# A change to a kernel

A Trainium2 kernel in raw Bass. Each change is traced through the code before it is run; then its result is given, and at the end why.

## The inputs

From the reference program:

~~~python
kernel_name = 'mk_macaron_d1_jaxref_r8_92c561'
_drawn_inputs = setup_inputs
def setup_inputs(seed: int=0):
    np.random.seed(seed)
    _w = jnp.asarray
    def _L0_attn_setup():
        import jax, jax.numpy as jnp
        import numpy as np
        B, L, D_INNER, N_STATE, DT_RANK = (2, 128, 256, 16, 64)
        key = jax.random.key(seed)
        k0, k1, k2, k3 = jax.random.split(key, 4)
        x = jax.random.normal(k0, (B, L, D_INNER), dtype=jnp.float32)
        W_x = jax.random.normal(k1, (DT_RANK + 2 * N_STATE, D_INNER), dtype=jnp.float32) * 0.02
        W_dt = jax.random.uniform(k2, (D_INNER, DT_RANK), minval=-0.1, maxval=0.1, dtype=jnp.float32)
        inv_dt_min = float(np.log(np.expm1(0.001)))
        inv_dt_max = float(np.log(np.expm1(0.1)))
        b_dt = jax.random.uniform(k3, (D_INNER,), minval=inv_dt_min, maxval=inv_dt_max, dtype=jnp.float32)
        A_log = jnp.log(jnp.broadcast_to(jnp.arange(1, N_STATE + 1, dtype=jnp.float32), (D_INNER, N_STATE)))
        D = jnp.ones((D_INNER,), dtype=jnp.float32)
        return {'x': x, 'W_x': W_x, 'W_dt': W_dt, 'b_dt': b_dt, 'A_log': A_log, 'D': D}
    _L0_attn_in = _L0_attn_setup()
    def _L0_ffn_setup():
        import jax, jax.numpy as jnp
        import numpy as np
        SEQ, BS, D, F, E = (128, 2, 256, 256, 8)
        key = jax.random.key(seed)
        ks = jax.random.split(key, 8)
        s = 0.02
        return {'hidden_states': jax.random.normal(ks[0], (SEQ, BS, D), jnp.float32), 'router_w': jax.random.normal(ks[1], (D, E), jnp.float32) * s, 'gate_w': jax.random.normal(ks[2], (E, D, F), jnp.float32) * s, 'up_w': jax.random.normal(ks[3], (E, D, F), jnp.float32) * s, 'down_w': jax.random.normal(ks[4], (E, F, D), jnp.float32) * s, 'shared_gate_w': jax.random.normal(ks[5], (D, F), jnp.float32) * s, 'shared_up_w': jax.random.normal(ks[6], (D, F), jnp.float32) * s, 'shared_down_w': jax.random.normal(ks[7], (F, D), jnp.float32) * s}
    _L0_ffn_in = _L0_ffn_setup()
    _d = {'L0_attn_x': _L0_attn_in['x'], 'L0_attn_W_x': _L0_attn_in['W_x'], 'L0_attn_W_dt': _L0_attn_in['W_dt'], 'L0_attn_b_dt': _L0_attn_in['b_dt'], 'L0_attn_A_log': _L0_attn_in['A_log'], 'L0_attn_D': _L0_attn_in['D'], 'L0_ffn_router_w': _L0_ffn_in['router_w'], 'L0_ffn_gate_w': _L0_ffn_in['gate_w'], 'L0_ffn_up_w': _L0_ffn_in['up_w'], 'L0_ffn_down_w': _L0_ffn_in['down_w'], 'L0_ffn_shared_gate_w': _L0_ffn_in['shared_gate_w'], 'L0_ffn_shared_up_w': _L0_ffn_in['shared_up_w'], 'L0_ffn_shared_down_w': _L0_ffn_in['shared_down_w']}
    _x0 = _d['L0_attn_x']
    _d['L0_attn_x'] = jax.random.normal(jax.random.fold_in(jax.random.key(seed), 1), (4, 512, 256), dtype=_x0.dtype)
    del _x0
    return _d
def setup_inputs(seed=0):
    import zlib
    import numpy as np
    out = dict(_drawn_inputs(seed))
    spreads = {'L0_attn_D': (1.0, 0.2)}
    factors = {'L0_attn_W_x': 4.722,
     'L0_attn_W_dt': 8.0,
     'L0_attn_b_dt': 7.197,
     'L0_attn_A_log': 6.79,
     'L0_ffn_router_w': 8.0,
     'L0_ffn_gate_w': 8.0,
     'L0_ffn_up_w': 8.0,
     'L0_ffn_down_w': 8.0,
     'L0_ffn_shared_gate_w': 4.54,
     'L0_ffn_shared_up_w': 4.483,
     'L0_ffn_shared_down_w': 4.482}
    for name, (base, spread) in spreads.items():
        noise = np.random.default_rng([zlib.crc32(name.encode()), seed]).standard_normal(out[name].shape)
        drawn = base * np.exp(spread * noise) if base else spread * noise
        out[name] = jnp.asarray(drawn.astype(out[name].dtype))
    for name, factor in factors.items():
        out[name] = (out[name] * factor).astype(out[name].dtype)
    return out
~~~

## The kernel

This version passes the check below. Parts that the changes do not touch are left out, as marked.

~~~python
from contextlib import ExitStack
import concourse.bass as bass
from concourse import mybir
ALU = mybir.AluOpType
ACT = mybir.ActivationFunctionType
AX = mybir.AxisListType
F32 = mybir.dt.float32
BF16 = mybir.dt.bfloat16
I32 = mybir.dt.int32
U32 = mybir.dt.uint32
P = 128
LN_EPS = 1e-5
def macaron_kernel(nc, x, w_xT, w_dtT, b_dt, a_log, d_skip, router_w, gate_w, up_w, down_w,
                   sh_gate_w, sh_up_w, sh_down_w, out):
    BATCH, L, D = x.shape
    E, _, F = gate_w.shape
    R = w_dtT.shape[0]
    N = a_log.shape[1]
    KC = D // P
    LT = L // P
    GT = BATCH * LT
    TOK = GT * P
    RUNS = 2
    NR = GT + E - 1
    WIDE = (D, 2 * D)
    XR = 7
    AHEAD = 3
    RING = 4
    TURNS = 3
    STATES = BATCH * N
    DIAGONAL = (2, 5, 6, 7)
    BY_DVE = (((2, 2, LT, 1, 1, LT, LT, LT, 0, 0, 0, 1, 0, 0, 0, 0),) + ((1, 1, LT, 0, 0, LT, LT, LT, 0, 0, 0, 1, 0, 0, 0, 0),) * 2
              + ((1, 1, 2, 1, 1, 1, 1, 0, 1, 1, 1, 0, 1, 1, 1, 1),))
    ROUTES = (2, 8, 13)
    SINGLE = ((5, 7, 8, 9), (4, 5, 6, 7))
    DRAINS = (10, 16, 19)
    SHARED = E
    assert D == F == KC * P and L == 512 and GT == 16 and E == 8 and NR == 23 and N == 16
    x_rows = x.rearrange("b l d -> (b l) d").rearrange("(t p) d -> p t d", p=P)
    rows = [nc.dram_tensor(f"rows{r}", [TOK, WIDE[r]], F32, kind="Internal").ap() for r in range(RUNS)]
    row_tiles = [t.rearrange("(t p) w -> p t w", p=P) for t in rows]
    pairs = rows[1].rearrange("t (h d) -> (t h) d", h=2)
    token_out = nc.dram_tensor("token_out", [TOK, D], F32, kind="Internal").ap()
    c_dram = nc.dram_tensor("c_dram", [BATCH, N, L], F32, kind="Internal").ap()
    out_flat = out.rearrange("b l d -> (b l) d")
    token_out_tiles = token_out.rearrange("(t p) d -> p t d", p=P)
    with ExitStack() as ctx:
        def sb(name, shape, dt=F32):
            return ctx.enter_context(nc.sbuf_tensor(name, shape, dt))
        def sem(name):
            return ctx.enter_context(nc.semaphore(name))
# ... lines 52 to 67 left out
        before = sb("before", [P, P], BF16)
# ... lines 69 to 128 left out
        pair = [ctx.enter_context(nc.psum_tensor(f"bank{2 * i}", [P, 2, 512], F32)) for i in range(4)]
        bank = [pair[i // 2][:, i % 2, :] for i in range(8)]
        H = bank[0:2]
        T, Y = bank[2], bank[3]
        YA = bank[6:8]
        YS = bank[4:6]
        DBX = (pair[0], pair[2])
        YR = (Y, YS[0])
        SEQ = [b[:, 0:2 * NR].rearrange("p (c j) -> p c j", c=2) for b in (YA[0], T)]
        B_T = Y[:, 0:BATCH * LT * N].rearrange("p (b i n) -> p b i n", b=BATCH, i=LT)
        LG = [b.rearrange("p (i e) -> p i e", e=E) for b in (YS[0][:, 0:GT * E], Y[:, 256:256 + GT * E])]
        RANKS = (YS[1][:, 0:E * GT], Y[:, 0:E * GT])
        COUNTS = (YS[1][:, E * GT:2 * E * GT], Y[:, E * GT:2 * E * GT])
# ... lines 142 to 174 left out
        c_in = [sem(f"c_in{u}") for u in range(RING)]
        sc_da, sc_act, sc_dve, sc_dbx, sc_h, sc_g, sc_tp, sc_x = (
            sem(f"sc_{s}") for s in ("da", "act", "dve", "dbx", "h", "g", "tp", "x"))
        sc_last = sem("sc_last")
        def pj_bank(b, k):
            return H[k] if b == 0 else T
        def rest_bank(b, k):
            return YA[k] if b == 0 else T
        def turn_bank(c, q):
            return ((T, Y), (T, Y if q < 2 else T), (T, T))[c][q % 2]
        def shared_banks(r, b, fo):
            return (H[0], H[1]) if fo == 0 else (YS[0], YS[1]) if r == 1 else (YA[0], YA[1]) if b in (0, 3) else (T, Y)
        def hidden_rows(r, b):
            return sg_h if (r, b) == (0, 3) else sh_h[:, b % 2]
        def shared_out(r, q):
            return YA[q % 2] if r == 1 or q // 2 == 1 else YS[q % 2]
        def states_by(engine, s):
            return sum(engine in (("dve",) if v else ()) + (("act",) if v < LT else ()) for v in sum(BY_DVE, ())[0:s])
        def by_diagonal(s):
            return s // N < BATCH - 1 and s % N in DIAGONAL
        def half(h):
            return slice(h * L // 2, (h + 1) * L // 2)
        def last_one(s):
            return s == STATES - 1
        def seq(b):
            return slice((b % 2) * L, (b % 2 + 1) * L)
        block = ctx.enter_context(nc.Block())
        def uses(u):
            return len(range(u, NR, 4))
        def xr_uses(u):
            return len(range(u, NR, XR))
        @block.sync
        def _(sp):
            def rows_of(b):
                return slice(b * LT, (b + 1) * LT)
# ... lines 210 to 227 left out
            def xn_rows(r):
                for b in range(BATCH):
                    if b < BATCH - 1:
                        sp.wait_ge(rt_act, (GT - LT) * r + LT * (b + 1))
                    else:
                        sp.wait_ge(rt_pool, LT * (r + 1))
                    sp.dma_start(row_tiles[r][:, rows_of(b), 0:D], xn[:, rows_of(b), :]).then_inc(xn_out, 16)
            def rest_rows(b):
                sp.wait_ge(sh_x, GT // 2 + LT // 2 * (b + 1))
                sp.dma_start(row_tiles[1][:, rows_of(b), D:], x_sb[:, rows_of(b), :]).then_inc(rest_out, 16)
            def rows_out(b):
                sp.wait_ge(pj_copy, b + 1)
                sp.dma_start(c_dram[b], proj[R + N:]).then_inc(c_rows, 16)
            def c_load(s):
                if s % N == 0:
                    sp.wait_ge(c_rows, 16 * (s // N + 1))
                if s >= RING:
                    sp.wait_ge(sc_g, s - RING + 1)
                sp.dma_start(c_sb[:, s % RING, :], c_dram[s // N, s % N:s % N + 1, :].to_broadcast([P, L])).then_inc(c_in[s % RING], 16)
# ... lines 247 to 265 left out
        def _(pool):
            chain = [0]
            def link(ins):
                chain[0] += 1
                ins.then_inc(pool_chain, 1)
                pool.wait_ge(pool_chain, chain[0])
# ... lines 272 to 289 left out
            def rstd_of(c, b):
                tiles = slice(b * LT, (b + 1) * LT)
                pool.wait_ge(ln_stats, BATCH * c + b + 1)
                link(nc.gpsimd.tensor_scalar(var_eps[:, tiles], mv[:, tiles, 1], 1.0, LN_EPS, ALU.mult, ALU.add))
                nc.gpsimd.tensor_tensor(rstd[:, tiles], var_eps[:, tiles], neg_half[:], ALU.pow).then_inc(ln_rstd, 1)
            def normalise(c, b, only=None):
                pool.wait_ge(ln_rstd, BATCH * c + b + 1)
                for i in range(LT * b, LT * (b + 1)) if only is None else (LT * b + only,):
                    nc.gpsimd.tensor_scalar(xn[:, i], x_sb[:, i, :], mv[:, i, 0:1], rstd[:, i:i + 1],
                                            ALU.subtract, ALU.mult).then_inc(ln_xn, 1)
            def experts(r):
# ... lines 301 to 307 left out
                def gather_half(j, h, done):
                    nc.gpsimd.indirect_dma_start(
                        out=xr[:, j, h * D:(h + 1) * D], out_offset=None, in_=pairs,
                        in_offset=bass.IndirectOffsetOnAxis(ap=row_pair[:, h, j:j + 1], axis=0),
                        bounds_check=2 * TOK - 1, oob_is_err=False).then_inc(done[j], 16)
# ... lines 313 to 315 left out
                if r == 0:
# ... lines 317 to 319 left out
                    for j in range(XR):
                        gather(j)
                else:
                    pool.wait_ge(rt_pair, 1)
                    pool.wait_ge(xn_out, 16 * BATCH * 2)
# ... lines 325 to 343 left out
            def combine(b):
                if b == 1:
                    pool.wait_ge(sh_x, LT)
                pool.wait_ge(back_in[b], 16)
                tiles = slice(LT * b, LT * (b + 1))
                nc.gpsimd.tensor_tensor(x_sb[:, tiles], xn[:, tiles], x_sb[:, tiles], ALU.add).then_inc(back_x[b], 1)
            def scan(b):
                for n in range(N):
# ... lines 352 to 362 left out
                    if b == 0 and n in SINGLE[0]:
                        normalise(1, BATCH - 1, SINGLE[0].index(n))
                    if b > 0 and n == (3 if b < BATCH - 1 else 2):
                        rstd_of(2, b - 1)
                    if 0 < b < BATCH - 1 and n in SINGLE[1]:
# ... lines 368 to 388 left out
        def _(act):
            def ln_copy(c, q):
                act.wait_ge(ln_tp, (GT // 2) * c + q + 1)
                src = turn_bank(c, q).rearrange("p (i k t) -> p i k t", i=2, k=KC)
                dst = xnT[:, :, 2 * q * P:(2 * q + 2) * P].rearrange("p k (i t) -> p i k t", i=2)
                nc.scalar.activation(dst, src, ACT.Copy).then_inc(ln_xnT, 1)
            def ln_copies(c, b):
                for q in range(2 * b, 2 * b + 2):
                    ln_copy(c, q)
# ... lines 398 to 410 left out
                def tanh(j):
                    act.wait_ge(ff_gu, NR * r + j + 1)
                    if r > 0 or j >= 2:
                        act.wait_ge(ff_mul, NR * r + j - 1)
                    nc.scalar.activation(th[:, j % 2], H[j % 2][:, 0:F], ACT.Tanh, scale=0.5).then_inc(ff_tanh, 1)
                def copy(j):
                    act.wait_ge(ff_tp, NR * r + j + 1)
                    nc.scalar.activation(tt[:, j % 2, 0:KC], T[:, 0:KC * P].rearrange("p (a t) -> p a t", t=P),
                                         ACT.Copy).then_inc(ff_tpc, 1)
# ... lines 420 to 430 left out
            def scale(r, b):
                act.wait_ge(rt_score, r + 1)
                for i in range(LT * b, LT * (b + 1)):
                    nc.scalar.activation(xn[:, i], xn[:, i], ACT.Copy, scale=score[:, 2, i:i + 1]).then_inc(rt_act, 1)
            def route(r):
                act.wait_ge(rt_top, r + 1)
                nc.scalar.activation(score[:, 0], top[:], ACT.Exp, scale=-1.0).then_inc(rt_exp, 1)
            def project_copy(b):
                act.wait_ge(pj_all, b + 1)
                if b > 0:
                    act.wait_ge(c_rows, 16 * b)
                    act.wait_ge(pj_bt, b)
                nc.scalar.activation(proj, pj_bank(b, 0)[0:R + 2 * N, :], ACT.Copy).then_inc(pj_copy, 1)
            def project_abs(b, k):
                act.wait_ge(pj_z, KC * b + k + 1)
                if b > 0:
                    act.wait_ge(pj_rest, KC * b)
                nc.scalar.activation(w_exp[:, k], pj_bank(b, k), ACT.Abs, bias=b_sb[:, k:k + 1]).then_inc(pj_abs, 1)
                if b > 0:
                    nc.scalar.activation(dt_sb[:, k, seq(b)], pj_bank(b, k), ACT.Relu, bias=b_sb[:, k:k + 1]).then_inc(pj_max, 1)
            def project_exp(b):
                act.wait_ge(pj_abs, KC * (b + 1))
                nc.scalar.activation(w_exp[:], w_exp[:], ACT.Exp, scale=-1.0).then_inc(pj_exp, 1)
            def project_ln(b):
                act.wait_ge(pj_exp, b + 2)
                act.wait_ge(pj_sum, KC * b)
                nc.scalar.activation(log_w, w_exp[:], ACT.Ln, bias=1.0).then_inc(pj_ln, 1)
            def first_exp(k):
                act.wait_ge(pj_abs, k + 1)
                nc.scalar.activation(w_exp[:, k], w_exp[:, k], ACT.Exp, scale=-1.0).then_inc(pj_exp, 1)
            def first_ln(h):
                act.wait_ge(pj_exp, KC)
                nc.scalar.activation(log_w[:, :, half(h)], w_exp[:, :, half(h)], ACT.Ln, bias=1.0).then_inc(pj_ln, 1)
            def first_relu(h):
                for k in range(KC):
                    step = nc.scalar.activation(dt_sb[:, k, half(h)], pj_bank(0, k)[:, half(h)], ACT.Relu, bias=b_sb[:, k:k + 1])
                step.then_inc(pj_max, 1)
            def decay(s):
                if s >= RING:
                    act.wait_ge(sc_h, s - RING + 1)
                for k in range(KC):
                    nc.scalar.activation(da[:, s % RING, k, 1:L], dt_sb[:, k, seq(s // N)][:, 1:L], ACT.Exp,
                                         scale=a_neg[:, k, s % N:s % N + 1]).then_inc(sc_da, 1)
            def outer(s):
                b, n = divmod(s, N)
                mine = LT - BY_DVE[b][n]
                if mine == 0:
                    return
                if s >= TURNS:
                    act.wait_ge(sc_dbx, s - TURNS + 1)
                act.wait_ge(pj_btc, b + 1)
                act.wait_ge(pj_dtx, 2 * b + (mine + 1) // 2)
                for i in range(mine):
                    step = nc.scalar.activation(dbx_t[:, s % TURNS, i, :], dtx_t[:, b % 2, i, :], ACT.Copy, scale=b_t[:, b, i, n:n + 1])
                step.then_inc(sc_act, 1)
            def ahead(s):
                if s % N == 0:
                    act.wait_ge(pj_dt, KC * (s // N + 1))
                decay(s)
                outer(s)
            def scan(b):
                more = b + 1 < BATCH
                for n in range(N):
                    if N * b + n + AHEAD < STATES:
                        ahead(N * b + n + AHEAD)
                    if b == 0 and n == 0:
                        ln_copy(1, 5)
                    if more and (b, n) in ((0, 1), (2, 0)):
                        project_copy(b + 1)
                    halves = (3, 5) if b == 0 else (1, 2)
                    if more and n in halves:
                        project_abs(b + 1, halves.index(n))
                    if more and n == halves[1] + 1:
                        project_exp(b + 1)
                    if more and n == halves[1] + 2:
                        project_ln(b + 1)
                    if b == 0 and n == 15:
                        project_copy(2)
                    if b == 1 and n in (13, 14):
                        ln_copy(1, n - 7)
                    if b == 2 and n >= 13:
                        ln_copy(2, n - 13)
                    if b == 3 and n == 0:
                        ln_copy(2, 3)
                    if b == 3 and n in (10, 11):
                        ln_copy(2, n - 6)
            ln_copies(0, 0)
            shared_tanh(0, 0, 0)
            for b in range(1, BATCH):
                ln_copies(0, b)
            route(0)
            scale(0, 0)
            shared_tanh(0, 0, 1)
            scale(0, 1)
            scale(0, 2)
            for fo in range(KC):
                shared_tanh(0, 1, fo)
            routed(0)
            act.wait_ge(a_log_in, 16)
            nc.scalar.activation(a_exp[:], a_in[:], ACT.Exp).then_inc(a_ready, 1)
            act.wait_ge(a_ready, 1)
            nc.scalar.activation(a_neg[:], a_exp[:], ACT.Copy, scale=-1.0).then_inc(a_ready, 1)
            for fo in range(KC):
                shared_tanh(0, 2, fo)
            for fo in range(KC):
                shared_tanh(0, 3, fo)
            ln_copies(1, 0)
            project_copy(0)
            for k in range(KC):
                project_abs(0, k)
                first_exp(k)
            for h in range(2):
                first_ln(h)
            for h in range(2):
                first_relu(h)
            nc.scalar.preload_act_table_set("exp_and_others")
            act.wait_ge(a_ready, 2)
            for s in range(AHEAD):
                ahead(s)
                ln_copy(1, s + 2)
            for b in range(BATCH):
                scan(b)
            for fo in range(KC):
                shared_tanh(1, 0, fo)
            shared_tanh(1, 1, 0)
            ln_copies(2, BATCH - 1)
            route(1)
            shared_tanh(1, 1, 1)
            for b in range(BATCH - 1):
                scale(1, b)
                shared_tanh(1, 2 + b // KC, b % KC)
            shared_tanh(1, 3, 1)
            routed(1)
        @block.tensor
        def _(pe):
            def ln_transposes(c, q):
                pe.wait_ge(ln_xn, GT * c + 2 * q + 2)
                if c == 2:
                    pe.wait_ge(ln_xnT, (GT // 2) * c + q)
                    pe.wait_ge(pj_dtx, 2 * BATCH)
                elif c == 1:
                    if q == 0:
                        pe.wait_ge(sh_hidden, 6)
                    if q == 6:
                        pe.wait_ge(pj_dtx, 2 * 3)
                    if q >= 2:
# ... lines 577 to 585 left out
            def ln_batch(c, b):
                for q in range(2 * b, 2 * b + 2):
                    ln_transposes(c, q)
            def route(r, b):
                c = 2 * r
                if r == 1:
                    pe.wait_ge(sc_dve, states_by("dve", min(N * (BATCH - 1) + (ROUTES + (N,))[b] + 3, STATES)))
                pe.wait_ge(ln_xnT, (GT // 2) * c + 2 * b + 2)
                for i in range(LT * b, LT * (b + 1)):
                    for k in range(KC):
                        last = nc.tensor.matmul(LG[r][:, i, :], xnT[:, k, i * P:(i + 1) * P], w_rt[:, k, :],
                                                start=(k == 0), stop=(k == KC - 1))
                last.then_inc(rt_logits, 1)
            def count(r):
                pe.wait_ge(rt_onehot, r + 1)
                flat = onehot[:].rearrange("p e i -> p (e i)")
                nc.tensor.matmul(RANKS[r], before[:], flat, start=True, stop=True)
                nc.tensor.matmul(COUNTS[r], ones[:], flat, start=True, stop=True).then_inc(rt_count, 1)
            def sequence(r):
                for i in range(GT):
                    if i % (GT // 2) == 0:
                        pe.wait_ge(rt_place, 2 * r + 1 + i // (GT // 2))
                    last = nc.tensor.matmul(SEQ[r].rearrange("p c j -> p (c j)"), of_place[:, i, :], ids[:, i].rearrange("p c j -> p (c j)"),
                                            start=(i == 0), stop=(i == GT - 1))
                last.then_inc(rt_seq, 1)
            def shared_down(r, b, halves=(0, 1)):
                pe.wait_ge(sh_hidden, 2 * (BATCH * r + b + 1))
                if (r, b) == (0, 0):
                    pe.wait_ge(shared_dn_in, 16)
                    pe.wait_ge(rt_read, 1)
                if (r, b) == (0, 1):
                    pe.wait_ge(rt_ids, 1)
                if (r, b) == (0, 2):
                    pe.wait_ge(ff_yc, NR)
                if (r, b) == (1, 0):
                    pe.wait_ge(sc_x, KC * BATCH)
                for q in (2 * b + h for h in halves):
                    if q >= (2, 4)[r == 0]:
                        pe.wait_ge(sh_x, (GT // 2) * r + q - 1)
                    for i in range(2):
                        for k in range(KC):
                            t = (2 * q + i) % LT
                            last = nc.tensor.matmul(shared_out(r, q)[:, i * D:(i + 1) * D], hidden_rows(r, b)[:, k, t * P:(t + 1) * P],
                                                    w_dn[:, k, SHARED, :], start=(k == 0), stop=(k == KC - 1))
                    last.then_inc(sh_y, 1)
            def shared_gate_up(r, b, fo, parts=(0, 1)):
                if (r, b) == (1, 0):
                    pe.wait_ge(sc_h, STATES - 1 + fo)
                elif b > 0 and (r, b, fo) not in ((0, 1, 1), (0, 3, 1)):
                    pe.wait_ge(sh_hidden, 2 * (BATCH * r + b - 1) + fo + 1)
                if (r, b, fo) == (0, 2, 0):
                    pe.wait_ge(ff_hidden, NR)
                elif (r, b, fo) == (0, 2, 1):
                    pe.wait_ge(ff_yc, NR)
                elif (r, b, fo) == (0, 3, 1):
                    pe.wait_ge(rt_ids, 1)
                pe.wait_ge(ln_xnT, (GT // 2) * 2 * r + 2 * b + 2)
                for part in parts:
                    for k in range(KC):
                        last = nc.tensor.matmul(shared_banks(r, b, fo)[part], w_gu[:, k, SHARED, part * F + fo * P:part * F + (fo + 1) * P],
                                                xnT[:, k, b * L:(b + 1) * L], start=(k == 0), stop=(k == KC - 1))
                if 1 in parts:
                    last.then_inc(sh_gu, 1)
            def routed(r):
                def turn(j):
                    u = j % XR
                    pe.wait_ge(ff_in[u], 16 * (xr_uses(u) * r + j // XR + 1))
                    if j >= 1:
                        pe.wait_ge(ff_tpc, NR * r + j)
                    for k in range(KC):
                        last = nc.tensor.transpose(T[:, k * P:(k + 1) * P], xr[:, u, k * P:(k + 1) * P], ident[:])
                    last.then_inc(ff_tp, 1)
                def gate_up(j):
                    pe.wait_ge(ff_wact, NR * r + j + 1)
                    pe.wait_ge(ff_wdve, NR * r + j + 1)
                    pe.wait_ge(ff_tpc, NR * r + j + 1)
                    if j >= 2:
                        pe.wait_ge(ff_hidden, NR * r + j - 1)
                    for f in range(2 * KC):
                        for k in range(KC):
                            last = nc.tensor.matmul(H[j % 2][:, f * P:(f + 1) * P], w_of[:, j % 2, k, f * P:(f + 1) * P],
                                                    tt[:, j % 2, k], start=(k == 0), stop=(k == KC - 1))
                    last.then_inc(ff_gu, 1)
                def down(j):
                    e = pe.value_load(expert[0:1, j:j + 1], min_val=0, max_val=E - 1)
                    pe.wait_ge(ff_hidden, NR * r + j + 1)
                    if j >= 2:
                        pe.wait_ge(ff_yc, NR * r + j - 1)
                    elif j == 1:
                        pe.wait_ge(sh_x, (1, GT)[r])
                    for k in range(KC):
                        last = nc.tensor.matmul(YR[j % 2][:, 0:D], h_sb[:, j % 2, k * P:(k + 1) * P], w_dn[:, k, bass.ds(e, 1), :].squeeze(1),
                                                start=(k == 0), stop=(k == KC - 1))
                    last.then_inc(ff_y, 1)
                pe.wait_ge(rt_expert, r + 1)
                if r == 0:
                    pe.wait_ge(experts_in, 16 * 3 * KC)
                shared_down(r, (1, BATCH - 1)[r], (0,))
                turn(0)
                shared_down(r, (1, BATCH - 1)[r], (1,))
                gate_up(0)
                turn(1)
                turn(2)
                for j in range(1, NR):
                    gate_up(j)
                    if j + 2 < NR:
                        turn(j + 2)
                    down(j - 1)
                down(NR - 1)
            def project(b):
                lo = b * L
                pe.wait_ge(ln_xnT, GT // 2 + 2 * b + 2)
                if b == 0:
                    pe.wait_ge(sh_hidden, 7)
                if b > 0:
                    pe.wait_ge(ln_xnT, (GT // 2 + 6, GT // 2 + 6, GT)[b - 1])
                    pe.wait_ge(pj_dtx, 2 * b)
                for k in range(KC):
                    mm = nc.tensor.matmul(pj_bank(b, 0)[0:R + 2 * N, :], w_x[:, k, :], xnT[:, k, lo:lo + L], start=(k == 0), stop=(k == KC - 1))
                mm.then_inc(pj_all, 1)
            def project_bt(b):
                pe.wait_ge(pj_copy, b + 1)
                if b == 0:
                    pe.wait_ge(sh_hidden, 6)
                else:
                    pe.wait_ge(sc_dve, states_by("dve", N * (b - 1) + (5 if b == 1 else 4) + 3))
                for i in range(LT):
                    mm = nc.tensor.transpose(B_T[:, b, i, :], proj[R:R + N, i * P:(i + 1) * P], ident[R:R + N, R:R + N])
                mm.then_inc(pj_bt, 1)
            def project_z(b, k):
                pe.wait_ge(pj_copy, b + 1)
                if b > 0 and k > 0:
                    pe.wait_ge(pj_max, KC * b + k)
                nc.tensor.matmul(pj_bank(b, k), w_dt[:, k * P:(k + 1) * P], proj[0:R], start=True, stop=True).then_inc(pj_z, 1)
            def turn_dt(b, h):
                if b == 0:
                    pe.wait_ge(pj_dt, h + 1)
                    pe.wait_ge(pj_max, KC)
                else:
                    pe.wait_ge(pj_dt, KC * (b + 1))
                if b > 0 and h > 0:
                    pe.wait_ge(pj_dtx, 2 * b + h)
                dst = H[h] if b == 0 else T
                for i in range(2):
                    for k in range(KC):
                        lo = (b % 2) * L + (2 * h + i) * P
                        mm = nc.tensor.transpose(dst[:, (i * KC + k) * P:(i * KC + k + 1) * P], dt_sb[:, k, lo:lo + P], ident[:])
                mm.then_inc(pj_tp, 1)
            def turn_dbx(s):
                if s >= 2:
                    pe.wait_ge(sc_h, s - 1)
                elif s == 1:
                    pe.wait_ge(sh_x, GT // 2)
                else:
                    pe.wait_ge(pj_dtx, 2)
                pe.wait_ge(sc_act, states_by("act", s + 1))
                pe.wait_ge(sc_dve, states_by("dve", s + 1))
                if by_diagonal(s):
                    pe.wait_ge(pj_dtx, 2 * (s // N + 1))
                for k in range(KC):
                    for i in range(LT):
                        turned = DBX[s % 2][:, k, i * P:(i + 1) * P]
                        if by_diagonal(s):
                            mm = nc.tensor.matmul(turned, dtx_t[:, (s // N) % 2, i, k * P:(k + 1) * P], dbx_t[:, s % TURNS, i, 0:P],
                                                  start=True, stop=True)
                        else:
                            mm = nc.tensor.transpose(turned, dbx_t[:, s % TURNS, i, k * P:(k + 1) * P], ident[:])
                mm.then_inc(sc_dbx, 1)
            def add(s):
                if s == 0:
                    pe.wait_ge(pj_dt, KC)
                elif s % N == 0:
                    pe.wait_ge(sc_x, KC * (s // N))
                if not last_one(s):
                    pe.wait_ge(sc_g, s + 1)
                for k in range(KC):
                    if last_one(s):
                        pe.wait_ge(sc_last, k + 1)
                    products = last if last_one(s) else gs[:, s % 2]
                    for i in range(LT):
                        mm = nc.tensor.matmul(YA[k][:, i * P:(i + 1) * P], products[:, k, i * P:(i + 1) * P], ident[:],
                                              start=(s % N == 0 and i == 0), stop=(s % N == N - 1), is_transpose=True, skip_group_check=True)
                mm.then_inc(sc_tp, 1)
            def skip(b):
                lo = b * L
                if b == 0:
                    pe.wait_ge(consts, 1 + KC)
                for k in range(KC):
                    for i in range(LT):
                        nc.tensor.matmul(YA[k][:, i * P:(i + 1) * P], xnT[:, k, lo + i * P:lo + (i + 1) * P], d_diag[:, k, :],
                                         start=False, stop=False, skip_group_check=True)
            def scan(b):
                more = b + 1 < BATCH
                for n in range(N):
                    s = N * b + n
                    if more and n == (5 if b == 0 else 4):
                        project_bt(b + 1)
                    if not more and n in ROUTES:
                        route(1, ROUTES.index(n))
                    if s + 2 < STATES:
                        turn_dbx(s + 2)
                    if s == 0:
                        ln_transposes(1, 5)
                    if last_one(s):
                        shared_gate_up(1, 0, 0)
                    if s > 0:
                        add(s - 1)
                    if s == 1:
                        project(1)
                    halves = (3, 5) if b == 0 else (0, 1)
                    if more and n in halves:
                        project_z(b + 1, halves.index(n))
                    if n == (7, 5, 5, 3)[b]:
                        skip(b)
                    turns = (11, 12) if b == 0 else (8, 10)
                    if more and n in turns:
                        turn_dt(b + 1, turns.index(n))
                    if b == 1 and n in (12, 13):
                        ln_transposes(1, n - 6)
                    if b == 2 and n >= 12:
                        ln_transposes(2, n - 12)
                    if b == 3 and n in (9, 10):
                        ln_transposes(2, n - 5)
                    if (b, n) in ((0, 14), (1, N - 1)):
                        project(b + 2)
            pe.wait_ge(consts, 1)
            for _ in range(14):
                nc.tensor.matmul(YA[1][:, 0:P], ident[:], ident[:], start=True, stop=True)
            pe.wait_ge(router_in, 16)
            ln_batch(0, 0)
            pe.wait_ge(shared_in, 16 * 2)
            shared_gate_up(0, 0, 0)
            ln_batch(0, 1)
            route(0, 0)
            ln_batch(0, 2)
            ln_batch(0, 3)
            route(0, 1)
            shared_gate_up(0, 0, 1, (0,))
            route(0, 2)
            shared_gate_up(0, 0, 1, (1,))
            route(0, 3)
            shared_gate_up(0, 1, 0, (0,))
            count(0)
            shared_gate_up(0, 1, 0, (1,))
            shared_gate_up(0, 1, 1)
            shared_down(0, 0, (0,))
            sequence(0)
            shared_down(0, 0, (1,))
            routed(0)
            for fo in range(KC):
                shared_gate_up(0, 2, fo)
            for fo in range(KC):
                shared_gate_up(0, 3, fo)
            ln_batch(1, 0)
            shared_down(0, 2, (0,))
            pe.wait_ge(small_in, 16 * 4)
            project(0)
            shared_down(0, 2, (1,))
            for k in range(KC):
                project_z(0, k)
            project_bt(0)
            shared_down(0, 3)
            for h in range(2):
                turn_dt(0, h)
            ln_transposes(1, 2)
            turn_dbx(0)
            ln_transposes(1, 3)
            turn_dbx(1)
            ln_transposes(1, 4)
            for b in range(BATCH):
                scan(b)
            add(STATES - 1)
            shared_gate_up(1, 0, 1)
            shared_gate_up(1, 1, 0)
            ln_transposes(2, 6)
            shared_down(1, 0, (0,))
            ln_transposes(2, 7)
            shared_down(1, 0, (1,))
            route(1, BATCH - 1)
            shared_gate_up(1, 1, 1)
            count(1)
            shared_gate_up(1, 2, 0)
            shared_down(1, 1)
            shared_gate_up(1, 2, 1)
            shared_gate_up(1, 3, 0)
            sequence(1)
            shared_gate_up(1, 3, 1)
            shared_down(1, 2)
            routed(1)
        @block.vector
        def _(dve):
            chain = [0]
            def link(ins):
                chain[0] += 1
                ins.then_inc(dve_chain, 1)
                dve.wait_ge(dve_chain, chain[0])
            def stats_of(c, b):
                for i in range(LT * b, LT * (b + 1)):
                    last = nc.vector.bn_stats(stats[:, i], x_sb[:, i, :])
                link(last)
                for i in range(LT * b, LT * (b + 1)):
                    last = nc.vector.bn_aggr(mv[:, i], stats[:, i])
                last.then_inc(ln_stats, 1)
            def normalise(c, b):
                dve.wait_ge(ln_stats, BATCH * c + b + 1)
                dve.wait_ge(ln_rstd, BATCH * c + b + 1)
                for i in range(LT * b, LT * (b + 1)):
                    nc.vector.tensor_scalar(xn[:, i], x_sb[:, i, :], mv[:, i, 0:1], rstd[:, i:i + 1],
                                            ALU.subtract, ALU.mult).then_inc(ln_xn, 1)
            def shared_hidden(r, b, fo):
                u = 2 * BATCH * r + 2 * b + fo
                dve.wait_ge(sh_tanh, u + 1)
                gate, up = shared_banks(r, b, fo)
                nc.vector.scalar_tensor_tensor(out=sh_q[:, fo], in0=sh_th[:, fo], scalar=1.0, in1=gate,
                                               op0=ALU.add, op1=ALU.mult).then_inc(sh_mul, 1)
                dve.wait_ge(sh_mul, u + 1)
                nc.vector.tensor_tensor(hidden_rows(r, b)[:, fo], sh_q[:, fo], up, ALU.mult).then_inc(sh_hidden, 1)
            def route(r):
                dve.wait_ge(rt_logits, BATCH * (r + 1))
                nc.vector.tensor_reduce(top[:], LG[r], AX.X, ALU.max).then_inc(rt_top, 1)
                dve.wait_ge(rt_top, r + 1)
                link(nc.vector.tensor_tensor(is_top[:], LG[r], top[:].unsqueeze(2).to_broadcast([P, GT, E]), ALU.is_equal))
                e_row = e_less[:].unsqueeze(1).to_broadcast([P, GT, E])
                link(nc.vector.tensor_tensor(cand[:], is_top[:], e_row, ALU.mult))
                link(nc.vector.tensor_reduce(first[:], cand[:], AX.X, ALU.min))
                nc.vector.tensor_tensor(onehot[:], e_less[:].unsqueeze(2).to_broadcast([P, E, GT]),
                                        first[:].unsqueeze(1).to_broadcast([P, E, GT]), ALU.is_equal).then_inc(rt_onehot, 1)
                if r == 1:
                    shared_result(1, 0)
                dve.wait_ge(rt_exp, r + 1)
                link(nc.vector.tensor_scalar(score[:, 1], score[:, 0], 1.0, None, ALU.add))
                nc.vector.reciprocal(score[:, 2], score[:, 1]).then_inc(rt_score, 1)
                if r == 1:
                    shared_hidden(1, 1, 1)
                dve.wait_ge(rt_count, r + 1)
                RANK, COUNT = (t[r].rearrange("p (e i) -> p e i", e=E) for t in (RANKS, COUNTS))
                flat = "p e i -> p (e i)"
                link(nc.vector.tensor_tensor_scan(upto[:].rearrange(flat), keep[:].rearrange(flat),
                                                  COUNT.rearrange(flat), 0.0, ALU.mult, ALU.add))
                nc.vector.tensor_tensor(slot_m[:, 0], upto[:], COUNT, ALU.subtract)
                link(nc.vector.tensor_tensor(over[:], upto[:, :, GT - 1:GT].to_broadcast([P, E, GT]),
                                             tile_first[:].unsqueeze(1).to_broadcast([P, E, GT]), ALU.is_gt))
                nc.vector.tensor_tensor(slot_m[:, 1], slot_m[:, 0], RANK, ALU.add).then_inc(rt_read, 1)
                link(nc.vector.tensor_reduce(n_tiles[:], over[:], AX.X, ALU.add))
                link(nc.vector.tensor_tensor_scan(tiles_upto[:], ones_e[:], n_tiles[:], 0.0, ALU.mult, ALU.add))
                link(nc.vector.tensor_tensor(start_e[:, 0], tiles_upto[:], n_tiles[:], ALU.subtract))
                link(nc.vector.tensor_scalar(start_e[:, 1], start_e[:, 0], float(P), None, ALU.mult))
                link(nc.vector.tensor_tensor(slot_m[:, 2], slot_m[:, 1], start_e[:, 1].unsqueeze(2).to_broadcast([P, E, GT]), ALU.add))
                link(nc.vector.tensor_tensor(slot_m[:, 3], slot_m[:, 2], onehot[:], ALU.mult))
                link(nc.vector.tensor_reduce(slot_f[:], slot_m[:, 3].rearrange("p e i -> p i e"), AX.X, ALU.add))
                shared_hidden(*((0, 0, 1), (1, 2, 0))[r])
                link(nc.vector.tensor_scalar(place[:, 0], slot_f[:], 1.0 / P, -(P / 2 - 0.5) / P, ALU.mult, ALU.add))
                link(nc.vector.tensor_scalar(place[:, 1], place[:, 0], 1.5 * 2.0 ** 23, -1.5 * 2.0 ** 23, ALU.add, ALU.add))
                link(nc.vector.scalar_tensor_tensor(out=place[:, 2], in0=place[:, 1], scalar=-float(P), in1=slot_f[:],
                                                    op0=ALU.mult, op1=ALU.add))
                link(nc.vector.tensor_tensor(here, tile_no[:].unsqueeze(1).to_broadcast([P, GT, NR]),
                                             place[:, 1].unsqueeze(2).to_broadcast([P, GT, NR]), ALU.is_equal))
                nc.vector.tensor_tensor(ids[:, :, 0], here, tile_one[:].unsqueeze(2).to_broadcast([P, GT, NR]), ALU.mult)
                nc.vector.tensor_scalar(ids[:, :, 1], here, part_no[:, 0:1], None, ALU.mult)
                for half in range(2):
                    some = slice(half * GT // 2, (half + 1) * GT // 2)
                    nc.vector.tensor_tensor(of_place[:, some], col_no[:].unsqueeze(1).to_broadcast([P, GT // 2, P]),
                                            place[:, 2, some].unsqueeze(2).to_broadcast([P, GT // 2, P]),
                                            ALU.is_equal).then_inc(rt_place, 1)
                link(nc.vector.tensor_tensor(past, tiles_upto[:].unsqueeze(1).to_broadcast([P, NR, E]),
                                             tile_no[:].unsqueeze(2).to_broadcast([P, NR, E]), ALU.is_le))
                link(nc.vector.tensor_reduce(expert_f[:], past, AX.X, ALU.add))
                nc.vector.tensor_scalar(expert[:], expert_f[:], float(E - 1), None, ALU.min).then_inc(rt_expert, 1)
            def row_ids(r):
# ... lines 955 to 962 left out
                nc.vector.tensor_tensor(row_token[:], row_f[:, 1], row_f[:, 0], ALU.add).then_inc(rt_ids, 1)
            def shared_result(r, b, halves=(0, 1)):
                if r == 0 and b >= 2:
                    dve.wait_ge(back_x[b], 1)
                for q in (2 * b + h for h in halves):
                    dve.wait_ge(sh_y, (GT // 2) * r + q + 1)
                    rows = x_sb[:, 2 * q:2 * q + 2]
# ... lines 970 to 977 left out
            def routed(r):
# ... lines 979 to 987 left out
                def result(j):
# ... lines 989 to 994 left out
                    if r == 0:
                        nc.vector.tensor_scalar(y_sb[:, u], YR[j % 2][:, 0:D], 0.25, None, ALU.mult).then_inc(ff_yc, 1)
                    else:
                        nc.vector.scalar_tensor_tensor(out=y_sb[:, u], in0=YR[j % 2][:, 0:D], scalar=0.25,
                                                       in1=xr[:, j % XR, D:], op0=ALU.mult, op1=ALU.add).then_inc(ff_yc, 1)
# ... lines 1000 to 1007 left out
            def combine(b):
                dve.wait_ge(sh_x, LT // 2 * (b + 1))
                dve.wait_ge(back_in[b], 16)
                tiles = slice(LT * b, LT * (b + 1))
                nc.vector.tensor_tensor(x_sb[:, tiles], xn[:, tiles], x_sb[:, tiles], ALU.add).then_inc(back_x[b], 1)
            def project_bt(b):
                dve.wait_ge(pj_bt, b + 1)
                nc.vector.tensor_copy(b_t[:, b], B_T[:, b]).then_inc(pj_btc, 1)
            def project_w(b, k):
                if b == 0:
                    dve.wait_ge(pj_exp, k + 1)
                elif k == 0:
                    dve.wait_ge(pj_exp, b + 2)
                    dve.wait_ge(pj_max, KC * (b + 1))
                else:
                    dve.wait_ge(pj_dt, KC * b + 1)
                nc.vector.tensor_scalar(rest_bank(b, k), w_exp[:, k], 1.0, -1.0, ALU.add, ALU.add).then_inc(pj_w, 1)
                dve.wait_ge(pj_w, KC * b + k + 1)
                nc.vector.tensor_tensor(rest_bank(b, k), w_exp[:, k], rest_bank(b, k), ALU.subtract).then_inc(pj_rest, 1)
            def project_dt(b, k):
                dve.wait_ge(pj_ln, b + 2)
                dve.wait_ge(pj_rest, KC * b + k + 1)
                nc.vector.tensor_tensor(pj_bank(b, k), log_w[:, k], pj_bank(b, k), ALU.add).then_inc(pj_sum, 1)
                dve.wait_ge(pj_sum, KC * b + k + 1)
                nc.vector.tensor_tensor(dt_sb[:, k, seq(b)], pj_bank(b, k), dt_sb[:, k, seq(b)], ALU.add).then_inc(pj_dt, 1)
            def first_dt():
                dve.wait_ge(pj_rest, KC)
                for h in range(2):
                    dve.wait_ge(pj_ln, h + 1)
                    part = pair[3][:, :, half(h)]
                    nc.vector.tensor_tensor(part, log_w[:, :, half(h)], part, ALU.add).then_inc(pj_sum, 1)
                for h in range(2):
                    dve.wait_ge(pj_sum, h + 1)
                    dve.wait_ge(pj_max, h + 1)
                    now = dt_sb[:, :, half(h)]
                    nc.vector.tensor_tensor(now, pair[3][:, :, half(h)], now, ALU.add).then_inc(pj_dt, 1)
            def project_dtx(b, h):
                dve.wait_ge(pj_tp, 2 * b + h + 1)
                src = (H[h] if b == 0 else T).rearrange("p (i d) -> p i d", i=2)
                nc.vector.tensor_tensor(dtx_t[:, b % 2, 2 * h:2 * h + 2, :], src, xn[:, LT * b + 2 * h:LT * b + 2 * h + 2, :],
                                        ALU.mult).then_inc(pj_dtx, 1)
            def outer(s):
                b, n = divmod(s, N)
                mine = BY_DVE[b][n]
                if mine == 0:
                    return
                if s >= TURNS:
                    dve.wait_ge(sc_dbx, s - TURNS + 1)
                if n == 0:
                    dve.wait_ge(pj_dtx, 2 * (b + 1))
                if b == BATCH - 1:
                    dve.wait_ge(rt_logits, BATCH + sum(p + 3 <= n for p in ROUTES))
                if by_diagonal(s):
                    nc.vector.tensor_tensor(dbx_t[:, s % TURNS, :, 0:P], ident[:].unsqueeze(1).to_broadcast([P, LT, P]),
                                            B_T[:, b, :, n:n + 1].to_broadcast([P, LT, P]), ALU.mult).then_inc(sc_dve, 1)
                else:
                    nc.vector.tensor_tensor(dbx_t[:, s % TURNS, LT - mine:, :], dtx_t[:, b % 2, LT - mine:, :],
                                            B_T[:, b, LT - mine:, n:n + 1].to_broadcast([P, mine, D]), ALU.mult).then_inc(sc_dve, 1)
            def scan(b):
                more = b + 1 < BATCH
                for n in range(N):
                    s = N * b + n
                    if s + 2 < STATES:
                        outer(s + 2)
                    dve.wait_ge(sc_dbx, s + 1)
                    dve.wait_ge(sc_da, KC * (s + 1))
                    if s >= RING:
                        dve.wait_ge(sc_g, s - RING + 1)
                    if s == 0:
                        dve.wait_ge(da_zero, 1)
                    flat = "p k t -> p (k t)"
                    nc.vector.tensor_tensor_scan(hs[:, s % RING].rearrange(flat), da[:, s % RING].rearrange(flat),
                                                 DBX[s % 2][:, :, :].rearrange(flat), 0.0, ALU.mult, ALU.add).then_inc(sc_h, 1)
                    if b == 0 and n == 3:
                        dve.wait_ge(sh_x, GT // 2)
                        stats_of(1, BATCH - 1)
                    if not more and n == 5:
                        normalise(2, b - 1)
                    if b > 0 and n == 1:
                        add_y(b - 1)
                    if b > 0 and n == 2:
                        dve.wait_ge(sc_x, KC * b)
                        stats_of(2, b - 1)
                    if more and n == (5 if b == 0 else 4):
                        project_bt(b + 1)
                    sums = (9, 10) if b == 0 else (6, 8)
                    if more and n in sums:
                        project_dt(b + 1, sums.index(n))
                    rests = (8, 9) if b == 0 else (5, 7)
                    if more and n in rests:
                        project_w(b + 1, rests.index(n))
                    products = (12, 13) if b == 0 else (10, 12)
                    if more and n in products:
                        project_dtx(b + 1, products.index(n))
            def last_product():
                dve.wait_ge(sc_h, STATES)
                dve.wait_ge(c_in[(STATES - 1) % RING], 16 * ((STATES - 1) // RING + 1))
                dve.wait_ge(sc_dbx, STATES)
                for k in range(KC):
                    nc.vector.tensor_tensor(last[:, k], hs[:, (STATES - 1) % RING, k], c_sb[:, (STATES - 1) % RING],
                                            ALU.mult).then_inc(sc_last, 1)
            def add_y(b):
                dve.wait_ge(sc_tp, N * (b + 1))
                for k in range(KC):
                    rows = x_sb[:, b * LT:(b + 1) * LT, k * P:(k + 1) * P]
                    nc.vector.tensor_tensor(rows, rows, YA[k].rearrange("p (i d) -> p i d", i=LT), ALU.add).then_inc(sc_x, 1)
            for b in range(BATCH):
                dve.wait_ge(x_in[b], 16)
                stats_of(0, b)
                if b > 0:
                    normalise(0, b - 1)
            normalise(0, BATCH - 1)
            shared_hidden(0, 0, 0)
            dve.wait_ge(consts, 1)
            route(0)
            row_ids(0)
            for fo in range(KC):
                shared_hidden(0, 1, fo)
            dve.wait_ge(experts_in, 16 * 3 * KC)
            weights(0, 0)
            shared_result(0, 0)
            shared_result(0, 1)
            routed(0)
            dve.wait_ge(small_in, 16 * 4)
            shared_hidden(0, 2, 0)
            combine(0)
            dve.wait_ge(back_x[0], 1)
            stats_of(1, 0)
            shared_hidden(0, 2, 1)
            normalise(1, 0)
            for fo in range(KC):
                shared_hidden(0, 3, fo)
            dve.wait_ge(back_x[1], 1)
            stats_of(1, 1)
            shared_result(0, 2)
            dve.wait_ge(sh_x, LT // 2 * 3)
            stats_of(1, 2)
            project_bt(0)
            for k in range(KC):
                project_w(0, k)
            first_dt()
            shared_result(0, 3, (0,))
            for h in range(2):
                project_dtx(0, h)
            outer(0)
            shared_result(0, 3, (1,))
            outer(1)
            for b in range(BATCH):
                scan(b)
            last_product()
            add_y(BATCH - 1)
            dve.wait_ge(sc_x, KC * BATCH)
            stats_of(2, BATCH - 1)
            shared_hidden(1, 0, 0)
            normalise(2, BATCH - 1)
            shared_hidden(1, 0, 1)
            shared_hidden(1, 1, 0)
            route(1)
            shared_hidden(1, 2, 1)
            shared_result(1, 1)
            row_ids(1)
            shared_hidden(1, 3, 0)
            weights(1, 0)
# ... lines 1171 to 1174 left out
_NAMES = ['x', 'W_x', 'W_dt', 'b_dt', 'A_log', 'D', 'router_w', 'gate_w', 'up_w', 'down_w',
          'shared_gate_w', 'shared_up_w', 'shared_down_w']
def kernel(**inputs):
# ... lines 1178 to 1182 left out
    for name in _NAMES:
# ... lines 1184 to 1191 left out
        args.append(nc.dram_tensor("in_" + name, a.shape, mybir.dt.from_np(a.dtype), kind="ExternalInput").ap())
    shape = np.asarray(inputs["L0_attn_x"]).shape
    out = nc.dram_tensor("out", shape, F32, kind="ExternalOutput").ap()
# ... lines 1195 to 1198 left out
~~~

## The check

Each version is built for the chip and then run in the instruction-level simulator with its race detector on. The run must end, and the outputs must be finite and agree with the reference within bounds. A version can fail by a data race, a semaphore race, a deadlock, NaN or inf, wrong values, a read of memory that it has not written, or a refusal by the build. The simulator fills memory that was never written with NaN and refuses most reads of bytes that still belong to an earlier tile.

## Change 1, to the kernel above

~~~diff
--- before.py
+++ after.py
@@ -500,9 +500,9 @@
                     halves = (3, 5) if b == 0 else (1, 2)
                     if more and n in halves:
                         project_abs(b + 1, halves.index(n))
-                    if more and n == halves[1] + 1:
+                    if more and n == (halves[1] if b == 0 else halves[1] + 1):
                         project_exp(b + 1)
-                    if more and n == halves[1] + 2:
+                    if more and n == (halves[1] + 1 if b == 0 else halves[1] + 2):
                         project_ln(b + 1)
                     if b == 0 and n == 15:
                         project_copy(2)
@@ -708,7 +708,7 @@
                 if b == 0:
                     pe.wait_ge(sh_hidden, 6)
                 else:
-                    pe.wait_ge(sc_dve, states_by("dve", N * (b - 1) + (5 if b == 1 else 4) + 3))
+                    pe.wait_ge(sc_dve, states_by("dve", N * (b - 1) + 8))
                 for i in range(LT):
                     mm = nc.tensor.transpose(B_T[:, b, i, :], proj[R:R + N, i * P:(i + 1) * P], ident[R:R + N, R:R + N])
                 mm.then_inc(pj_bt, 1)
@@ -778,7 +778,7 @@
                 more = b + 1 < BATCH
                 for n in range(N):
                     s = N * b + n
-                    if more and n == (5 if b == 0 else 4):
+                    if more and n == 5:
                         project_bt(b + 1)
                     if not more and n in ROUTES:
                         route(1, ROUTES.index(n))
@@ -797,7 +797,7 @@
                         project_z(b + 1, halves.index(n))
                     if n == (7, 5, 5, 3)[b]:
                         skip(b)
-                    turns = (11, 12) if b == 0 else (8, 10)
+                    turns = (10, 11) if b == 0 else (8, 10)
                     if more and n in turns:
                         turn_dt(b + 1, turns.index(n))
                     if b == 1 and n in (12, 13):
@@ -822,11 +822,10 @@
             route(0, 1)
             shared_gate_up(0, 0, 1, (0,))
             route(0, 2)
+            route(0, 3)
             shared_gate_up(0, 0, 1, (1,))
-            route(0, 3)
-            shared_gate_up(0, 1, 0, (0,))
             count(0)
-            shared_gate_up(0, 1, 0, (1,))
+            shared_gate_up(0, 1, 0)
             shared_gate_up(0, 1, 1)
             shared_down(0, 0, (0,))
             sequence(0)
@@ -1088,7 +1087,7 @@
                     if b > 0 and n == 2:
                         dve.wait_ge(sc_x, KC * b)
                         stats_of(2, b - 1)
-                    if more and n == (5 if b == 0 else 4):
+                    if more and n == 6:
                         project_bt(b + 1)
                     sums = (9, 10) if b == 0 else (6, 8)
                     if more and n in sums:
@@ -1096,7 +1095,7 @@
                     rests = (8, 9) if b == 0 else (5, 7)
                     if more and n in rests:
                         project_w(b + 1, rests.index(n))
-                    products = (12, 13) if b == 0 else (10, 12)
+                    products = (11, 12) if b == 0 else (10, 12)
                     if more and n in products:
                         project_dtx(b + 1, products.index(n))
             def last_product():
~~~

### Trace

1. Hunks in order.
 - ACT `scan`, b=0 only: `project_exp(1)` moves from n=6 to 5 and `project_ln(1)` from 7 to 6 (`w_exp`, `log_w`, `pj_exp`, `pj_ln`).
 - PE `project_bt(b)`, b>0: the `sc_dve` bound uses state offset 8 for every b. It was 8 for b=1 and 7 for b=2,3.
 - PE `scan`: `project_bt(b+1)` at n=5 for every b (was 5, 4, 4). It writes `B_T`, bank 3.
 - PE `scan`: `turn_dt(1,h)` at n=10,11 (was 11,12), bank T.
 - PE start: `route(0,3)` goes before part 1 of `shared_gate_up(0,0,1)`, and `count(0)` before all of `shared_gate_up(0,1,0)`.
 - DVE `scan`: `project_bt(b+1)` at n=6 (was 5, 4, 4).
 - DVE `scan`: `project_dtx(1,h)` at n=11,12 (was 12,13).

2. ACT hunk. At n=5 `project_abs(1,1)` is issued first and brings `pj_abs` to 4. `project_exp(1)` then waits `pj_abs >= 4`, so the in-place Exp follows both Abs writes by semaphore. At n=6 `project_ln(1)` waits `pj_exp >= 3` (two from `first_exp`, one from here) and `pj_sum >= 2`, both from `first_dt`, whose reads of `log_w` are then over. DVE readers of the previous `w_exp` are closed by `pj_rest >= 2` in `project_abs`. Where `log_w` lies is left out, but `first_ln` wrote it earlier still. `project_abs(1,1)` needs `pj_z >= 4` from PE n=5, where `project_z(1,1)` needs `pj_max >= 3`, given by `project_abs(1,0)` at ACT n=3. No cycle.

3. `B_T` is in bank Y, and DVE's `outer` reads it there directly. Could PE's transposes collide with such a read? The Trainium skill's PSUM page says two engines on one bank and quadrant collide even at different columns, so other columns are no defence.
 - PE waits for `states_by("dve", N*(b-1)+8)`, all DVE outers through n=7. Row 0 of `BY_DVE` has entries 2,2,4,1,1,4,4,4 for n=0..7, so the bound is 8 increments. Rows 1 and 2 have 1,1,4,0,0,4,4,4, six each.
 - DVE issues `outer(s + 2)` at the head of each trip. In trip n=5 that is state 7, covered by PE's bound. In trip n=6 it is state 8, now issued before DVE's `dve.wait_ge(pj_bt, b + 1)`. This is the new window.

4. State 8 has `BY_DVE[b][8]` = 0 in rows 0, 1 and 2, so `if mine == 0: return` emits nothing. States 9 and 10 are also 0. The next outer that really reads bank Y is state 11 in trip n=9, after `project_bt` in trip n=6 has waited for `pj_bt`. Could a later increment meet PE's bound early? Increments come from one DVE FIFO, each for its own state, and the last counted is state 7's. The bound is exact. ACT outers read SBUF `b_t[:, b]`, not bank Y, and each batch has its own part. Bank Y is free of collisions for all three batches.

5. Is there a cycle at PE n=5? PE waits on DVE's outer of state 7, at the head of DVE trip 5. That outer waits for `turn_dbx` of state 4, PE trip 2. DVE trips up to 4 need `turn_dbx` through state 4 and `sc_g` for state 0 of the batch, well behind PE trip 4. With b>=1, DVE's `project_w(b+1,0)` stands at the end of trip 5, after that outer, and needs PE's `project_z` from trips 0 and 1. DVE trip 6 needs `turn_dbx` of state 6 (PE trip 4), then `pj_bt` (PE trip 5). Nothing closes back.

6. Later users of the moved copy and transposes: `b_t` for the next batch is first needed at ACT trip 13 through `pj_btc`; DVE supplies it in trip 6. Overwriting `proj` waits `pj_bt >= b` in `project_copy`: `project_copy(2)`, at b=0 n=15, needs 2, given at b=0 n=5; `project_copy(3)`, at b=2 n=0, needs 3, given at b=1 n=5. Both hold.

7. `turn_dt(1,0)` at PE n=10 waits `pj_dt >= 4`: two from `first_dt`, one from DVE n=9, one from DVE n=10. DVE n=10 scans state 10 (`turn_dbx` in PE trip 8), then runs `project_dt(1,1)`, needing `pj_rest >= 4` from n=9 and `pj_ln >= 3`. PE arrives and waits, with `turn_dbx(12)` already issued. The last `pj_dt` also ends DVE's reads of T, and ACT's reads ended with `pj_max >= 4`, demanded by `project_w(1,0)`. T is free.

8. DVE n=11: scan of state 11 uses PE trip 9, then `project_dtx(1,0)` waits `pj_tp >= 3` from PE n=10. PE n=11: `turn_dbx(13)` waits `sc_h >= 12`, incremented before that product; `turn_dt(1,1)` waits `pj_dtx >= 3`, which protects T from the overwrite. DVE n=12 scans state 12 (PE trip 10), then takes `pj_tp >= 4`. `dtx_t` slot 1 has no earlier batch's readers. `project(2)` writes T at n=14 behind `pj_dtx >= 4`. Pool waits on `gs` are partly left out; the adds stay in the same trips.

9. PE start. `route(0,3)` writes LG in bank 4, while `shared_gate_up(0,0,1)` uses banks 6 and 7 and is PE's own neighbour. `count(0)` writes bank 5 and waits `rt_onehot >= 1`. DVE reaches that after `shared_hidden(0,0,0)`, whose gate and up were issued earlier, and `rt_logits >= 4`, all given before `count`. Nothing there needs `shared_gate_up(0,1,0)`. DVE's later `shared_hidden(0,0,1)` needs the gate/up pair that still precedes `count`.

10. `shared_gate_up(0,1,0)` now emits both parts together after `pe.wait_ge(sh_hidden, 1)`, so banks 0 and 1 are free; `sh_gu` is still incremented once, in the same sequence. `shared_gate_up(0,1,1)` reuses T and Y after `route(0,3)` waited `ln_xnT >= 8`, ending ACT's reads. The later overwrite of bank 5 by `shared_down(0,0)` keeps `rt_read`. `sequence(0)` into bank 6 follows `sh_hidden >= 2`.

11. Weighing: no suspicion reaches a fault. The riskiest new place is DVE passing trip 6's outer before waiting for `pj_bt`, with PE writing bank Y; the zero at n=8 in `BY_DVE` with `if mine == 0: return`, together with the uniform bound of 8, closes it. Arithmetic is unchanged, so the forecast is a pass, with slight doubt for the left-out pool lines.

Verdict before the run: it passes the check (chance of passing: 94 in 100).

### Result

The version passed the check.

## Why change 1 passed

A near version failed with a data race:

~~~text
PsumBankConflict: PSUM bank conflict (core 0): PE WRITE(bank2) and the earlier DVE READ(bank2) both use PSUM bank 3, partitions 0-31, and nothing orders them: the earlier instruction is DVE instruction #302 and engine PE is only synchronized with DVE instructions through #300.
Prior Instruction I-7598 : DVE TensorTensor wait:S[sc_dbx]>=21 out=[dt.float32@dbx_t_set+2048:[[3072, 128], [256, 4], [1, 128]]] in=[dt.float32@ident_set:[[128, 128], [0, 4], [1, 128]], dt.float32@bank2_set+583:[[1024, 128], [16, 4], [0, 128]]] op=AluOpType.mult  update:S[sc_dve]++1
[cut]
~~~

From that version to this one:

~~~diff
--- before.py
+++ after.py
@@ -709,5 +709,5 @@
                     pe.wait_ge(sh_hidden, 6)
                 else:
-                    pe.wait_ge(sc_dve, states_by("dve", N * (b - 1) + (5 if b == 1 else 4) + 3))
+                    pe.wait_ge(sc_dve, states_by("dve", N * (b - 1) + 8))
                 for i in range(LT):
                     mm = nc.tensor.transpose(B_T[:, b, i, :], proj[R:R + N, i * P:(i + 1) * P], ident[R:R + N, R:R + N])
@@ -779,5 +779,5 @@
                 for n in range(N):
                     s = N * b + n
-                    if more and n == (5 if b == 0 else 4):
+                    if more and n == 5:
                         project_bt(b + 1)
                     if not more and n in ROUTES:
@@ -1088,5 +1088,5 @@
                         dve.wait_ge(sc_x, KC * b)
                         stats_of(2, b - 1)
-                    if more and n == (6 if b == 0 else 5):
+                    if more and n == 6:
                         project_bt(b + 1)
                     sums = (9, 10) if b == 0 else (6, 8)
~~~

The tightest place is bank Y (bank 3). DVE's `outer` reads `B_T` there in both its diagonal and its plain form, while PE's `project_bt` transposes the next batch into it. DVE runs `outer(s + 2)` at the head of a trip, before its wait on `pj_bt`. PE must therefore wait for every `B_T` read that DVE can reach before that wait.

In this version DVE waits in trip 6, so its outers through state 8 of the batch may already be issued. State 8 has 0 in `BY_DVE` rows 0 to 2 and emits nothing. State 7 is the last reader, and `states_by("dve", N * (b - 1) + 8)` covers it.

In the near version the bound for b=2 was 16+4+3=23, so states through 22, while DVE waited in trip 5, after `outer(23)`. The message's read fits exactly. `bank2_set+583` is 512+71, bank 3 column 71, which is batch 1, n=7. Its wait `sc_dbx>=21` is 23-3+1. That is state 23, one past the bound.

The rule, from the message and the PSUM page of the Trainium skill: two engines on one bank and quadrant must be ordered, whatever the columns.

The trace in hindsight. The forecast was right. Steps 3 and 4 decided it: they compared the last `B_T` read before DVE's `pj_bt` wait with PE's bound, and used the zeros for states 8, 9 and 10. Recounts agree: 8 increments in row 0 and six in rows 1 and 2 through n=7, `pj_dt >= 4`, `pj_tp >= 3`, `sc_h >= 12`. Step 8 left the Pool waits on `gs` open, and step 2 left the place of `log_w` open. The result settles both for the simulator; no run on the chip is shown.

To carry over. When a consumer's semaphore wait moves to a later loop trip, list the reads it now issues before that wait and check that the producer's count bound covers the last one sharing the PSUM bank. Count table entries that emit no instruction as such.
